# A change to a kernel

A Trainium2 kernel in raw Bass. Each change is traced through the code before it is run; then its result is given, and at the end why.

## The inputs

From the reference program:

~~~python
kernel_name = 'mk_xattn_ffn_d1_seqx_r8_43a415'
~~~

The reference program's inputs, by name, type and shape:

~~~text
x: float32 [128, 64, 128]
ctx_1024: float32 [128, 64, 128]
L0_xattn_Wq: float32 [128, 128]
L0_xattn_bq: float32 [128]
L0_xattn_Wk: float32 [128, 128]
L0_xattn_bk: float32 [128]
L0_xattn_Wv: float32 [128, 128]
L0_xattn_bv: float32 [128]
L0_xattn_Wo: float32 [128, 128]
L0_xattn_bo: float32 [128]
L0_ffn_Wr: float32 [8, 128]
L0_ffn_br: float32 [8]
L0_ffn_W1: float32 [8, 512, 128]
L0_ffn_b1: float32 [8, 512]
L0_ffn_W2: float32 [8, 128, 512]
L0_ffn_b2: float32 [8, 128]
~~~

## The kernel

This version passes the check below. Parts that the changes do not touch are left out, as marked.

~~~python
import concourse.bass as bass
from concourse import mybir
from contextlib import ExitStack
import numpy as np
P = 128
D = 128
SEQ = 64
BATCH = 128
TOK = BATCH * SEQ
NT = TOK // P
GT = 4
NG = NT // GT
GW = GT * P
H = 16
DK = D // H
HP = H // 2
E = 8
F = 512
FC = F // P
CAP = TOK + P
NB = TOK // P + E
PADS = NB - TOK // P
ROWS = E * CAP + PADS * P
KR = 4
RW = 2 * D + 4
ID = 2 * D
EPS = 1e-5
SCALE = float(1.0 / np.sqrt(np.float32(DK)))
C_ID, C_TRI, C_ONE, C_OB, C_JM, C_PREF, C_BASE, C_LIM, C_BLK, C_EPS, C_END = np.cumsum(
# ... lines 30 to 53 left out
        self.it, self.r, self.ring = it, r, ring
        self.n = it * ring + r
    def back(self, k):
        q, r = divmod(self.r - k, self.ring)
        return Step(self.it + q if q else self.it, r, self.ring)
def need(eng, sem, value):
    if not isinstance(value, int) or value > 0:
        eng.wait_ge(sem, value)
def steps(eng, first, last, ring, body, peel=0, tail=0):
    lo = -(-max(first, peel) // ring)
    hi = (last - tail) // ring
    for n in range(first, lo * ring):
        body(Step(n // ring, n % ring, ring))
    if hi - lo > 1:
        with eng.Fori(lo, hi) as it:
            for r in range(ring):
                body(Step(it, r, ring))
    else:
        hi = lo
    for n in range(hi * ring, last):
        body(Step(n // ring, n % ring, ring))
def build(nc, x, ctxT, wq, wk, wv, wo, bq, bk, bv, bo, wr, br, w1, b1, w2, b2, con, pad, ids, out):
    f32, i32 = mybir.dt.float32, mybir.dt.int32
    ALU, ACT, AX = mybir.AluOpType, mybir.ActivationFunctionType, mybir.AxisListType
    x_v = x.rearrange("(t p) d -> p t d", p=P)
    rows = nc.dram_tensor("rows", (ROWS, RW), f32).ap()
    ctx = ExitStack()
    with ctx:
        def sb(name, *shape, dt=f32):
            return ctx.enter_context(nc.sbuf_tensor(name, list(shape), dt))
        def sem(name):
            return ctx.enter_context(nc.semaphore(name))
        def sems(name, n):
            return [sem(f"{name}{i}") for i in range(n)]
        X = sb("X", P, NT, D)
        BIG = sb("BIG", P, 3 * TOK)
        QT = BIG[:, 0:TOK]
        KT = BIG[:, TOK:2 * TOK]
        V = BIG[:, 2 * TOK:3 * TOK]
        C = sb("C", P, C_END)
        ident, tri, ones = C[:, C_ID:C_ID + P], C[:, C_TRI:C_TRI + P], C[:, C_ONE:C_ONE + P]
        WQ, WK, WV, WO = (sb(n, P, D) for n in ("WQ", "WK", "WV", "WO"))
        BV, BO = sb("BV", P, D), sb("BO", P, D)
        BQK = sb("BQK", P, 2)
        WR, BR = sb("WR", P, E), sb("BR", P, E)
        STAT = sb("STAT", P, GT, 6)
        MS = sb("MS", P, 4, GT)
        MV = sb("MV", P, 2, 2, GT)
        SD = sb("SD", P, 2, GT)
        RSTD = sb("RSTD", P, GT)
        QS = sb("QS", P, KR, P)
        KJ = sb("KJ", P, KR, 2, 4, SEQ)
        KM = sb("KM", P, KR, 2, H, SEQ)
        SB = sb("SB", P, 2, H * SEQ)
        MX = sb("MX", P, 2, H)
        PT = sb("PT", P, 2, HP, P)
        XN = SB[:].rearrange("p r (t d) -> p (r t) d", d=D)[:, 0:2 * GT, :].rearrange("p (r t) d -> p r t d", r=2)
        XNT = SB[:, 1, :].rearrange("p (r w) -> p r w", r=2)
        CT = PT[:, 0].rearrange("p (r a) d -> p r (a d)", r=2)
        VP = sb("VP", P, 2, 2, HP, 32)
        RD = sb("RD", P, P)
        OT = sb("OT", P, 2, P)
        def big(at, *shape):
            n = int(np.prod(shape))
            v = BIG[:, at:at + n]
            if len(shape) == 2:
                v = v.rearrange("p (a b) -> p a b", a=shape[0])
            if len(shape) == 3:
                v = v.rearrange("p (a b c) -> p a b c", a=shape[0], b=shape[1])
            return v, at + n
        at = 0
        RG, at = big(at, 2, GT, RW)
        X1T, at = big(at, 2, GW)
        LG, at = big(at, GT, E)
        TOP, at = big(at, GT)
        HOT, at = big(at, 2, GT, E)
        PREF, at = big(at, GT, E)
        BASE, at = big(at, GT + 1, E)
        POS, at = big(at, GT, E)
        DEST, at = big(at, GT)
        PADR, at = big(at, RW)
        CMP, at = big(at, NB * E)
        TE, at = big(at, 6, E)
        TB, at = big(at, 4, NB)
        W2, at = big(at, E, FC, D)
        B1, at = big(at, E, FC)
        B2, at = big(at, E, D)
        W1, at = big(at, 4, F)
        RT, at = big(at, 4, RW)
        XT, at = big(at, 2, P)
        HT, at = big(at, 2, F)
        YO, at = big(at, 4, D)
        assert at <= 3 * TOK
        IDS = sb("IDS", P, NT, dt=i32)
        DESTI = sb("DESTI", P, 2, GT, dt=i32)
        TABI = sb("TABI", 1, 2, NB, dt=i32)
        CNTI = sb("CNTI", 1, E, dt=i32)
        PS = ctx.enter_context(nc.psum_tensor("PS", [P, 8 * 512], f32))
        def bank(k, n=1):
            return PS[:, 512 * k:512 * (k + n)]
        con_in, con2_in, w2_in = sem("con_in"), sem("con2_in"), sem("w2_in")
        x_in, ct_in = sems("x_in", 2), sems("ct_in", 2)
        stat_done, mv_done, sd_done, rstd_done, xn_done = (sem(n) for n in ("stat_done", "mv_done", "sd_done", "rstd_done", "xn_done"))
# ... lines 157 to 161 left out
        qs_in, km_in = sems("qs_in", KR), sems("km_in", KR)
        kj_done, vp_done = sem("kj_done"), sem("vp_done")
        s_done, mx_done, sub_done, exp_done = (sem(n) for n in ("s_done", "mx_done", "sub_done", "exp_done"))
        pt_done, pt_ready, od_done, rd_done, ot_ready = (sem(n) for n in ("pt_done", "pt_ready", "od_done", "rd_done", "ot_ready"))
        wo_done, x1_done = sem("wo_done"), sem("x1_done")
        half_done, gap_done, half2, gap2 = (sem(n) for n in ("half_done", "gap_done", "half2", "gap2"))
        stat2, mv2, sd2, rstd2, xn2 = (sem(n) for n in ("stat2", "mv2", "sd2", "rstd2", "xn2"))
        x1c_done, id_done, xt2_done, x1t_ready = (sem(n) for n in ("x1c_done", "id_done", "xt2_done", "x1t_ready"))
        lg_done, lg_ready, top_done, eq_done, pref_done, best_done, hot_done = (
            sem(n) for n in ("lg_done", "lg_ready", "top_done", "eq_done", "pref_done", "best_done", "hot_done"))
        rank_done, base_step, pos_done, posm_done, dest_done, desti_done = (
            sem(n) for n in ("rank_done", "base_step", "pos_done", "posm_done", "dest_done", "desti_done"))
        base_carry = sem("base_carry")
        routed, sent = sems("routed", 2), sem("sent")
        padr_in, pads_out, pad_out = sem("padr_in"), sem("pads_out"), sem("pad_out")
        cnt_ready, tab_step, tab_ready = sem("cnt_ready"), sem("tab_step"), sem("tab_ready")
        rt_in, w1_in, y_out = sems("rt_in", 4), sems("w1_in", 4), sems("y_out", 4)
        bx_done, bxt_ready, h_done, hb_done, h_ready = (sem(n) for n in ("bx_done", "bxt_ready", "h_done", "hb_done", "h_ready"))
# ... lines 180 to 182 left out
        def _(sp):
            for dst, src in ((C[:], con), (WQ[:], wq), (WK[:], wk), (WV[:], wv), (BQK[:, 0:1], bq),
                             (BQK[:, 1:2], bk), (WO[:], wo), (BV[:], bv), (BO[:], bo), (WR[:], wr),
                             (BR[:], br), (IDS[:], ids)):
                sp.dma_start(dst, src).then_inc(con_in, 16)
            def load_group(s):
                def go(before):
                    if before:
                        sp.wait_ge(stat_done, s.n - 1)
                    sp.dma_start(X[:, bass.ds(s.n * GT, GT), :], x_v[:, bass.ds(s.n * GT, GT), :]).then_inc(x_in[s.r], 16)
                    if before:
                        sp.wait_ge(v_done, s.n - 1)
                        sp.wait_ge(k_done, s.n - 1)
                    sp.dma_start(CT[:, s.r, :], ctxT[:, bass.ds(s.n * GW, GW)]).then_inc(ct_in[s.r], 16)
                go(not isinstance(s.n, int) or s.n >= 2)
            steps(sp, 0, NG, 2, load_group, peel=2)
            sp.wait_ge(q_kept, NG)
            sp.wait_ge(zeroed, 2)
            def spread(s):
                need(sp, s_done, s.n - KR + 1)
                sp.dma_start(QS[:, s.r, :], QT[:, bass.ds(s.n * P, P)]).then_inc(qs_in[s.r], 16)
                sp.wait_ge(kj_done, s.n + 1)
                for g in range(4):
                    r = slice(32 * g, 32 * g + 32)
                    sp.dma_start(KM[r, s.r, :, 4 * g:4 * g + 4, :], KJ[r, s.r]).then_inc(km_in[s.r], 16)
            steps(sp, 0, NT, KR, spread, peel=4)
            sp.wait_ge(vp_done, NT)
            for r in range(KR):
                sp.wait_ge(qs_in[r], 16 * (NT // KR))
            sp.dma_start(PADR[:], pad).then_inc(padr_in, 16)
            sp.dma_start(W2[:], w2).then_inc(w2_in, 16)
            sp.dma_start(B1[:], b1).then_inc(w2_in, 16)
            sp.dma_start(B2[:], b2).then_inc(w2_in, 16)
            sp.wait_ge(padr_in, 16)
            for k in range(PADS):
                sp.dma_start(rows[E * CAP + k * P:E * CAP + (k + 1) * P, :], PADR[:]).then_inc(pads_out, 16)
            sp.wait_ge(cnt_ready, 1)
            for e in range(E):
                end = sp.value_load(CNTI[0:1, e:e + 1], min_val=0, max_val=ROWS - P)
                sp.dma_start(rows[bass.ds(end, P), :], PADR[:]).then_inc(pads_out, 16)
            sp.wait_ge(tab_ready, 1)
            sp.wait_ge(pads_out, 16 * (PADS + E))
            for r in range(2):
                sp.wait_ge(routed[r], 16 * GT * (NG // 2))
            def load_block(s):
                row = sp.value_load(TABI[0:1, 0, bass.ds(s.n, 1)], min_val=0, max_val=ROWS - P)
                ex = sp.value_load(TABI[0:1, 1, bass.ds(s.n, 1)], min_val=0, max_val=E - 1)
                need(sp, h_done, s.n - 3)
                sp.dma_start(W1[:, s.r, :], w1[:, bass.ds(ex * F, F)]).then_inc(w1_in[s.r], 16)
                need(sp, y_out[s.r], 16 * s.it)
                sp.dma_start(RT[:, s.r, :], rows[bass.ds(row, P), :]).then_inc(rt_in[s.r], 16)
            steps(sp, 0, NB, 4, load_block, peel=4)
        @block.gpsimd
        def _(pool):
# ... lines 237 to 267 left out
            def route(s):
                need(pool, routed[s.r], 16 * GT * s.it)
                nc.gpsimd.tensor_copy(RG[:, s.r, :, ID:ID + 1].bitcast(i32), IDS[:, bass.ds(s.n * GT, GT)].unsqueeze(2)).then_inc(id_done, 1)
                pool.wait_ge(id_done, s.n + 1)
                pool.wait_ge(desti_done, s.n + 1)
                pool.wait_ge(x1c_done, s.n + 1)
                pool.sem_inc(sent, 1)
                for t in range(GT):
                    nc.gpsimd.indirect_dma_start(
                        out=rows, out_offset=bass.IndirectOffsetOnAxis(ap=DESTI[:, s.r, t:t + 1], axis=0),
                        in_=RG[:, s.r, t, :], in_offset=None, bounds_check=last_row, oob_is_err=False).then_inc(routed[s.r], 16)
            pool.wait_ge(x1_done, NT)
            for r in range(KR):
                pool.wait_ge(qs_in[r], 16 * (NT // KR))
            steps(pool, 0, NG, 2, route, peel=2)
            def home(s):
                pool.wait_ge(yo_ready, s.n + 1)
                pool.sem_inc(sent, 1)
                nc.gpsimd.indirect_dma_start(
                    out=out, out_offset=bass.IndirectOffsetOnAxis(ap=RT[:, s.r, ID:ID + 1].bitcast(i32), axis=0),
                    in_=YO[:, s.r, :], in_offset=None, bounds_check=last_token, oob_is_err=False).then_inc(y_out[s.r], 16)
            steps(pool, 0, NB, 4, home)
            for r in range(4):
                pool.wait_ge(y_out[r], 16 * (NB // 4))
        @block.scalar
        def _(act):
            act.wait_ge(con_in, 16 * 12)
            def root(s, mv, sd, rstd):
                need(act, rstd, s.n - 1)
                act.wait_ge(mv, s.n + 1)
                nc.scalar.activation(SD[:, s.r, :], MV[:, s.r, 1, :], ACT.Sqrt, bias=C[:, C_EPS:C_EPS + 1]).then_inc(sd, 1)
            def keep(t):
                whole = not isinstance(t.n, int)
                if whole or t.n < NG:
                    root(t, mv_done, sd_done, rstd_done)
# ... lines 303 to 327 left out
            for r in range(KR):
                act.wait_ge(qs_in[r], 16 * (NT // KR))
            def stage3(t):
                whole = not isinstance(t.n, int)
                if whole or t.n < NG:
                    root(t, mv2, sd2, rstd2)
                if not whole and t.n < 1:
                    return
                s = t.back(1)
                need(act, routed[s.r], 16 * GT * s.it)
                nc.scalar.copy(RG[:, s.r, :, D:2 * D], X[:, bass.ds(s.n * GT, GT), :]).then_inc(x1c_done, 1)
                act.wait_ge(xt2_done, s.n + 1)
                need(act, lg_done, s.n - 1)
                nc.scalar.copy(X1T[:, s.r, :], bank(s.r)).then_inc(x1t_ready, 1)
            steps(act, 0, NG + 1, 2, stage3, peel=4, tail=1)
            def ffn(s):
                if not (isinstance(s.n, int) and s.n >= NB):
                    act.wait_ge(bx_done, s.n + 1)
# ... lines 346 to 349 left out
                b = s.back(1)
                act.wait_ge(hb_done, b.n + 1)
                nc.scalar.activation(HT[:, b.r % 2, :], HT[:, b.r % 2, :], ACT.Relu).then_inc(h_ready, 1)
            act.wait_ge(lg_done, NG)
            steps(act, 0, NB + 1, 4, ffn, peel=4, tail=1)
        @block.vector
        def _(dve):
            dve.wait_ge(con_in, 16 * 12)
            dve.wait_ge(bo_mm, 1)
            nc.vector.tensor_tensor(BO[:], bank(0)[:, 0:D], BO[:], ALU.add).then_inc(bo_ready, 1)
            def moments(src, s, stat, half, gap, mv, done):
                n = s.n
                need(dve, half, n)
                need(dve, mv, n)
                for t in range(GT):
                    last = nc.vector.bn_stats(STAT[:, t, :], src(t))
                last.then_inc(stat, 1)
                dve.wait_ge(stat, n + 1)
                m0, m1, v0, v1 = (STAT[:, :, k] for k in (1, 4, 2, 5))
                nc.vector.tensor_tensor(MS[:, 0, :], m0, m1, ALU.add)
                nc.vector.tensor_tensor(MS[:, 1, :], v0, v1, ALU.add)
                nc.vector.tensor_tensor(MS[:, 2, :], m0, m1, ALU.subtract).then_inc(half, 1)
                dve.wait_ge(half, n + 1)
                need(dve, done, n - 1)
                nc.vector.tensor_scalar(MV[:, s.r, 0, :], MS[:, 0, :], 0.5, None, ALU.mult)
                nc.vector.scalar_tensor_tensor(MS[:, 3, :], MS[:, 2, :], 0.25, MS[:, 2, :], ALU.mult, ALU.mult).then_inc(gap, 1)
                dve.wait_ge(gap, n + 1)
                nc.vector.scalar_tensor_tensor(MV[:, s.r, 1, :], MS[:, 1, :], 1.0 / D, MS[:, 3, :], ALU.mult, ALU.add).then_inc(mv, 1)
            def normalise(src, dst, s, sd, rstd, done):
                n = s.n
                need(dve, done, n)
                dve.wait_ge(sd, n + 1)
                nc.vector.reciprocal(RSTD[:], SD[:, s.r, :]).then_inc(rstd, 1)
                dve.wait_ge(rstd, n + 1)
                for t in range(GT):
                    last = nc.vector.tensor_scalar(dst(t), src(t), MV[:, s.r, 0, t:t + 1], RSTD[:, t:t + 1], ALU.subtract, ALU.mult)
                last.then_inc(done, 1)
            def stage1(s):
                whole = not isinstance(s.n, int)
                if whole or s.n < NG:
                    dve.wait_ge(x_in[s.r], 16 * (s.it + 1))
                    xg = X[:, bass.ds(s.n * GT, GT), :]
                    moments(lambda t: xg[:, t, :], s, stat_done, half_done, gap_done, mv_done, xn_done)
                if whole or 1 <= s.n < NG + 1:
# ... lines 394 to 396 left out
                    normalise(lambda t: xb[:, t, :], lambda t: XN[:, b.r, t, :], b, sd_done, rstd_done, xn_done)
# ... lines 398 to 431 left out
            dve.wait_ge(vp_done, NT)
            dve.wait_ge(x1_done, NT)
            nc.vector.tensor_copy(BASE[:, 0, :], C[:, C_BASE:C_BASE + E]).then_inc(base_carry, 1)
            def stage3(s):
                whole = not isinstance(s.n, int)
                if whole or s.n < NG:
                    xg = X[:, bass.ds(s.n * GT, GT), :]
                    moments(lambda t: xg[:, t, :], s, stat2, half2, gap2, mv2, xn2)
                if whole or 1 <= s.n < NG + 1:
                    b = s.back(1)
                    need(dve, routed[b.r], 16 * GT * b.it)
                    xb = X[:, bass.ds(b.n * GT, GT), :]
                    normalise(lambda t: xb[:, t, :], lambda t: RG[:, b.r, t, 0:D], b, sd2, rstd2, xn2)
                if not whole and s.n < 2:
                    return
                b = s.back(2)
                bank_b = bank(2 + b.r)
                need(dve, dest_done, b.n)
                need(dve, desti_done, b.n)
                dve.wait_ge(lg_done, b.n + 1)
                nc.vector.tensor_tensor(LG[:], bank_b[:, 0:GT * E].rearrange("p (t e) -> p t e", e=E),
                                        BR[:].unsqueeze(1).to_broadcast([P, GT, E]), ALU.add).then_inc(lg_ready, 1)
                dve.wait_ge(lg_ready, b.n + 1)
                nc.vector.tensor_reduce(TOP[:], LG[:], axis=AX.X, op=ALU.max).then_inc(top_done, 1)
                dve.wait_ge(top_done, b.n + 1)
                nc.vector.tensor_tensor(PREF[:], LG[:], TOP[:].unsqueeze(2).to_broadcast([P, GT, E]), ALU.is_ge).then_inc(eq_done, 1)
                dve.wait_ge(eq_done, b.n + 1)
                nc.vector.tensor_tensor(LG[:], PREF[:], C[:, C_PREF:C_PREF + E].unsqueeze(1).to_broadcast([P, GT, E]), ALU.mult).then_inc(pref_done, 1)
                dve.wait_ge(pref_done, b.n + 1)
                nc.vector.tensor_reduce(TOP[:], LG[:], axis=AX.X, op=ALU.max).then_inc(best_done, 1)
                dve.wait_ge(best_done, b.n + 1)
                need(dve, rank_done, b.n - 1)
                nc.vector.tensor_tensor(HOT[:, b.r], LG[:], TOP[:].unsqueeze(2).to_broadcast([P, GT, E]), ALU.is_ge).then_inc(hot_done, 1)
                dve.wait_ge(hot_done, b.n + 1)
                dve.wait_ge(rank_done, b.n + 1)
                dve.wait_ge(base_carry, b.n + 1)
                bk = bank(4 + b.r)
                for t in range(GT):
                    nc.vector.tensor_tensor(BASE[:, t + 1, :], BASE[:, t, :], bk[:, 32 + t * E:32 + t * E + E], ALU.add).then_inc(base_step, 1)
                    dve.wait_ge(base_step, b.n * GT + t + 1)
                nc.vector.tensor_tensor(POS[:], bk[:, 0:32].rearrange("p (t e) -> p t e", e=E), BASE[:, 0:GT, :], ALU.add).then_inc(pos_done, 1)
                dve.wait_ge(pos_done, b.n + 1)
                nc.vector.tensor_copy(BASE[:, 0, :], BASE[:, GT, :]).then_inc(base_carry, 1)
                nc.vector.tensor_tensor(LG[:], POS[:], HOT[:, b.r], ALU.mult).then_inc(posm_done, 1)
                dve.wait_ge(posm_done, b.n + 1)
                nc.vector.tensor_reduce(DEST[:], LG[:], axis=AX.X, op=ALU.add).then_inc(dest_done, 1)
                dve.wait_ge(dest_done, b.n + 1)
                need(dve, routed[b.r], 16 * GT * b.it)
                nc.vector.tensor_copy(DESTI[:, b.r, :], DEST[:]).then_inc(desti_done, 1)
            steps(dve, 0, NG + 2, 2, stage3, peel=4, tail=2)
            dve.wait_ge(base_carry, NG + 1)
            nc.vector.tensor_copy(CNTI[:], BASE[0:1, 0, :]).then_inc(cnt_ready, 1)
            made = [0]
            def link(ins):
                made[0] += 1
                ins.then_inc(tab_step, 1)
                dve.wait_ge(tab_step, made[0])
            def row(k):
                return TE[0:1, k, :]
            link(nc.vector.tensor_tensor(row(0), BASE[0:1, 0, :], C[0:1, C_BASE:C_BASE + E], ALU.subtract))
# ... lines 492 to 514 left out
            def ffn(s):
# ... lines 516 to 524 left out
                if whole or s.n >= 1:
# ... lines 526 to 531 left out
                    dve.wait_ge(yx_done, b.n + 1)
                    nc.vector.tensor_tensor(YO[:, b.r, :], YO[:, b.r, :], RT[:, b.r, D:2 * D], ALU.add).then_inc(yo_ready, 1)
            steps(dve, 0, NB + 1, 4, ffn, peel=4, tail=1)
        @block.tensor
        def _(pe):
# ... lines 537 to 603 left out
            pe.wait_ge(sub_done, NT)
            pe.wait_ge(x1_done, NT)
            pe.wait_ge(pt_ready, NT)
            def stage3(s):
                whole = not isinstance(s.n, int)
                if whole or s.n < NG:
                    pe.wait_ge(xn2, s.n + 1)
                    need(pe, x1t_ready, s.n - 1)
                    for t in range(GT):
                        last = nc.tensor.transpose(bank(s.r)[:, t * P:(t + 1) * P], RG[:, s.r, t, 0:D], ident)
                    last.then_inc(xt2_done, 1)
                if whole or s.n >= 1:
                    b = s.back(1)
                    pe.wait_ge(hot_done, b.n + 1)
                    need(pe, pos_done, b.n - 1)
                    hot = HOT[:, b.r].rearrange("p t e -> p (t e)")
                    nc.tensor.matmul(bank(4 + b.r)[:, 0:32], tri, hot, start=True, stop=True)
                    nc.tensor.matmul(bank(4 + b.r)[:, 32:64], ones, hot, start=True, stop=True).then_inc(rank_done, 1)
                if whole or s.n < NG:
                    pe.wait_ge(x1t_ready, s.n + 1)
                    need(pe, lg_ready, s.n - 1)
                    for t in range(GT):
                        last = nc.tensor.matmul(bank(2 + s.r)[:, t * E:(t + 1) * E], X1T[:, s.r, t * P:(t + 1) * P], WR[:], start=True, stop=True)
                    last.then_inc(lg_done, 1)
            steps(pe, 0, NG + 1, 2, stage3, peel=4, tail=1)
            pe.wait_ge(w2_in, 48)
            pe.wait_ge(tab_ready, 1)
            def transpose_rows(s):
                whole = not isinstance(s.n, int)
                pe.wait_ge(rt_in[s.r], 16 * (s.it + 1))
                need(pe, bxt_ready, s.n - 1)
                nc.tensor.transpose(bank(s.r % 2)[:, 0:P], RT[:, s.r, 0:D], ident).then_inc(bx_done, 1)
            def ffn(s):
# ... lines 637 to 639 left out
                if whole or 1 <= s.n < NB + 1:
                    b = s.back(1)
                    pe.wait_ge(bxt_ready, b.n + 1)
                    pe.wait_ge(w1_in[b.r], 16 * (b.it + 1))
                    need(pe, hb_done, b.n - 1)
                    for c in range(FC):
                        last = nc.tensor.matmul(bank(2 + b.r % 2)[:, c * P:(c + 1) * P], W1[:, b.r, c * P:(c + 1) * P],
                                                XT[:, b.r % 2, :], start=True, stop=True)
                    last.then_inc(h_done, 1)
                if whole or s.n >= 2:
                    b = s.back(2)
# ... lines 651 to 653 left out
                    for c in range(FC):
                        w = W2[:, bass.ds(ex, 1), c, :].rearrange("p a d -> p (a d)")
                        last = nc.tensor.matmul(bank(4 + b.r % 2)[:, 0:D], HT[:, b.r % 2, c * P:(c + 1) * P], w,
                                                start=c == 0, stop=c == FC - 1)
                    last.then_inc(y_done, 1)
            steps(pe, 0, NB + 2, 4, ffn, peel=4, tail=2)
def kernel(x, ctx_1024, L0_xattn_Wq, L0_xattn_bq, L0_xattn_Wk, L0_xattn_bk, L0_xattn_Wv, L0_xattn_bv,
# ... lines 661 to 663 left out
    def lay(a):
        return np.ascontiguousarray(a)
# ... lines 666 to 683 left out
    args = [nc.dram_tensor("in_" + k, a.shape, mybir.dt.from_np(a.dtype), kind="ExternalInput").ap()
            for k, a in arrays.items()]
    out = nc.dram_tensor("out", (TOK, D), mybir.dt.float32, kind="ExternalOutput").ap()
# ... lines 687 to 690 left out
~~~

## The check

Each version is built for the chip and then run in the instruction-level simulator with its race detector on. The run must end, and the outputs must be finite and agree with the reference within bounds. A version can fail by a data race, a semaphore race, a deadlock, NaN or inf, wrong values, a read of memory that it has not written, or a refusal by the build. The simulator fills memory that was never written with NaN and refuses most reads of bytes that still belong to an earlier tile. The race detector takes semaphore waits and drains, with what follows from them, as order. Queue order serves between TensorE's matmuls and transposes, except in the row-tile case below; on another engine it does not order a compute instruction's write after an earlier compute instruction's read, whatever the distance. It also counts as data races, when nothing orders them, two engines on one PSUM bank and 32-partition quadrant, reads included; two matmuls from different row tiles of one tiling mode into one bank and quadrant; and two Pool instructions in which different Q7 cores both read or both write the same 16 partitions, the cores being counted from each operand's start partition. A wait on an engine's compute instruction covers its earlier compute instructions. Most reads of SBUF or PSUM bytes last written under another tensor's name are refused, padding included.

## Change 1, to the kernel above

~~~diff
--- before.py
+++ after.py
@@ -22,6 +22,9 @@
 PADS = NB - TOK // P
 ROWS = E * CAP + PADS * P
 KR = 4
+ST = 4 * GT
+NS = NT // ST
+RR = 8
 RW = 2 * D + 4
 ID = 2 * D
 EPS = 1e-5
@@ -122,30 +125,36 @@
                 v = v.rearrange("p (a b c) -> p a b c", a=shape[0], b=shape[1])
             return v, at + n
         at = 0
-        RG, at = big(at, 2, GT, RW)
-        X1T, at = big(at, 2, GW)
-        LG, at = big(at, GT, E)
-        TOP, at = big(at, GT)
-        HOT, at = big(at, 2, GT, E)
-        PREF, at = big(at, GT, E)
-        BASE, at = big(at, GT + 1, E)
-        POS, at = big(at, GT, E)
-        DEST, at = big(at, GT)
+        RG, at = big(at, NT, RW)
+        X1T, at = big(at, ST * P)
+        STAT2, at = big(at, ST, 6)
+        MS2, at = big(at, 4, ST)
+        MV2, at = big(at, 1, 2, ST)
+        SD2, at = big(at, 1, ST)
+        RSTD2, at = big(at, ST)
+        LG, at = big(at, ST, E)
+        TOP, at = big(at, ST)
+        HOT, at = big(at, ST + 1, E)
+        PREF, at = big(at, ST, E)
+        BASE, at = big(at, E)
+        POS, at = big(at, ST + 1, E)
+        DEST, at = big(at, ST)
         PADR, at = big(at, RW)
         CMP, at = big(at, NB * E)
         TE, at = big(at, 6, E)
         TB, at = big(at, 4, NB)
-        W2, at = big(at, E, FC, D)
         B1, at = big(at, E, FC)
         B2, at = big(at, E, D)
-        W1, at = big(at, 4, F)
-        RT, at = big(at, 4, RW)
+        RT, at = big(at, RR, RW)
         XT, at = big(at, 2, P)
-        HT, at = big(at, 2, F)
-        YO, at = big(at, 4, D)
+        km = KM[:].rearrange("p r b h k -> p (r b h k)")
+        W2 = km[:, E * F:2 * E * F].rearrange("p (e c d) -> p e c d", e=E, c=FC)
+        HT = SB[:, 0, :].rearrange("p (r f) -> p r f", r=2)
+        YO = SB[:, 1, :].rearrange("p (r d) -> p r d", r=RR)
+        W1S = PT[:].rearrange("p r a b -> p (r a b)").rearrange("p (r f) -> p r f", r=4)
         assert at <= 3 * TOK
         IDS = sb("IDS", P, NT, dt=i32)
-        DESTI = sb("DESTI", P, 2, GT, dt=i32)
+        DESTI = sb("DESTI", P, 2, ST, dt=i32)
         TABI = sb("TABI", 1, 2, NB, dt=i32)
         CNTI = sb("CNTI", 1, E, dt=i32)
         PS = ctx.enter_context(nc.psum_tensor("PS", [P, 8 * 512], f32))
@@ -169,13 +178,14 @@
         x1c_done, id_done, xt2_done, x1t_ready = (sem(n) for n in ("x1c_done", "id_done", "xt2_done", "x1t_ready"))
         lg_done, lg_ready, top_done, eq_done, pref_done, best_done, hot_done = (
             sem(n) for n in ("lg_done", "lg_ready", "top_done", "eq_done", "pref_done", "best_done", "hot_done"))
-        rank_done, base_step, pos_done, posm_done, dest_done, desti_done = (
+        rank_done, base_first, pos_done, posm_done, dest_done, desti_done = (
             sem(n) for n in ("rank_done", "base_step", "pos_done", "posm_done", "dest_done", "desti_done"))
         base_carry = sem("base_carry")
-        routed, sent = sems("routed", 2), sem("sent")
+        routed, sent = sem("routed"), sem("sent")
         padr_in, pads_out, pad_out = sem("padr_in"), sem("pads_out"), sem("pad_out")
         cnt_ready, tab_step, tab_ready = sem("cnt_ready"), sem("tab_step"), sem("tab_ready")
-        rt_in, w1_in, y_out = sems("rt_in", 4), sems("w1_in", 4), sems("y_out", 4)
+        rt_in, w1_in, y_out = sems("rt_in", RR), sems("w1_in", 4), sems("y_out", RR)
+        w1_all = sem("w1_all")
         bx_done, bxt_ready, h_done, hb_done, h_ready = (sem(n) for n in ("bx_done", "bxt_ready", "h_done", "hb_done", "h_ready"))
         y_done, yx_done, yo_ready = sem("y_done"), sem("yx_done"), sem("yo_ready")
         block = ctx.enter_context(nc.Block())
@@ -206,32 +216,38 @@
                     r = slice(32 * g, 32 * g + 32)
                     sp.dma_start(KM[r, s.r, :, 4 * g:4 * g + 4, :], KJ[r, s.r]).then_inc(km_in[s.r], 16)
             steps(sp, 0, NT, KR, spread, peel=4)
+            sp.wait_ge(s_done, NT)
+            sp.dma_start(km[:, 0:E * F], w1).then_inc(w1_all, 16)
+            sp.dma_start(W2, w2).then_inc(w2_in, 16)
             sp.wait_ge(vp_done, NT)
             for r in range(KR):
                 sp.wait_ge(qs_in[r], 16 * (NT // KR))
             sp.dma_start(PADR[:], pad).then_inc(padr_in, 16)
-            sp.dma_start(W2[:], w2).then_inc(w2_in, 16)
             sp.dma_start(B1[:], b1).then_inc(w2_in, 16)
             sp.dma_start(B2[:], b2).then_inc(w2_in, 16)
             sp.wait_ge(padr_in, 16)
             for k in range(PADS):
                 sp.dma_start(rows[E * CAP + k * P:E * CAP + (k + 1) * P, :], PADR[:]).then_inc(pads_out, 16)
             sp.wait_ge(cnt_ready, 1)
-            for e in range(E):
+            for e in range(E // 2):
                 end = sp.value_load(CNTI[0:1, e:e + 1], min_val=0, max_val=ROWS - P)
                 sp.dma_start(rows[bass.ds(end, P), :], PADR[:]).then_inc(pads_out, 16)
             sp.wait_ge(tab_ready, 1)
+            sp.wait_ge(w1_all, 16)
             sp.wait_ge(pads_out, 16 * (PADS + E))
-            for r in range(2):
-                sp.wait_ge(routed[r], 16 * GT * (NG // 2))
+            sp.wait_ge(routed, 16 * NT)
             def load_block(s):
-                row = sp.value_load(TABI[0:1, 0, bass.ds(s.n, 1)], min_val=0, max_val=ROWS - P)
-                ex = sp.value_load(TABI[0:1, 1, bass.ds(s.n, 1)], min_val=0, max_val=E - 1)
-                need(sp, h_done, s.n - 3)
-                sp.dma_start(W1[:, s.r, :], w1[:, bass.ds(ex * F, F)]).then_inc(w1_in[s.r], 16)
-                need(sp, y_out[s.r], 16 * s.it)
-                sp.dma_start(RT[:, s.r, :], rows[bass.ds(row, P), :]).then_inc(rt_in[s.r], 16)
-            steps(sp, 0, NB, 4, load_block, peel=4)
+                whole = not isinstance(s.n, int)
+                if whole or s.n < NB:
+                    row = sp.value_load(TABI[0:1, 0, bass.ds(s.n, 1)], min_val=0, max_val=ROWS - P)
+                    need(sp, y_out[s.r], 16 * s.it)
+                    sp.dma_start(RT[:, s.r, :], rows[bass.ds(row, P), :]).then_inc(rt_in[s.r], 16)
+                if whole or s.n >= 3:
+                    b = s.back(3)
+                    ex = sp.value_load(TABI[0:1, 1, bass.ds(b.n, 1)], min_val=0, max_val=E - 1)
+                    need(sp, h_done, b.n - 3)
+                    sp.dma_start(W1S[:, b.r % 4, :], km[:, bass.ds(ex * F, F)]).then_inc(w1_in[b.r % 4], 16)
+            steps(sp, 0, NB + 3, RR, load_block, peel=RR, tail=3)
         @block.gpsimd
         def _(pool):
             nc.gpsimd.memset(KM[:], 0.0).then_inc(zeroed, 1)
@@ -265,41 +281,45 @@
                     last.then_inc(vp_done, 1)
             steps(pool, 0, NT + 3, KR, masks, peel=8, tail=3)
             last_row, last_token = pool.to_reg(ROWS - 1), pool.to_reg(TOK - 1)
+            pool.wait_ge(x1_done, NT)
+            for r in range(KR):
+                pool.wait_ge(qs_in[r], 16 * (NT // KR))
+            nc.gpsimd.tensor_copy(RG[:, :, ID:ID + 1].bitcast(i32), IDS[:].unsqueeze(2)).then_inc(id_done, 1)
+            pool.wait_ge(id_done, 1)
             def route(s):
-                need(pool, routed[s.r], 16 * GT * s.it)
-                nc.gpsimd.tensor_copy(RG[:, s.r, :, ID:ID + 1].bitcast(i32), IDS[:, bass.ds(s.n * GT, GT)].unsqueeze(2)).then_inc(id_done, 1)
-                pool.wait_ge(id_done, s.n + 1)
+                need(pool, routed, 16 * ST * (s.n - 1))
+                pool.wait_ge(dest_done, s.n + 1)
+                nc.gpsimd.tensor_copy(DESTI[:, s.r, :], DEST[:]).then_inc(desti_done, 1)
                 pool.wait_ge(desti_done, s.n + 1)
                 pool.wait_ge(x1c_done, s.n + 1)
                 pool.sem_inc(sent, 1)
-                for t in range(GT):
+                for t in range(ST):
+                    at = s.n * ST + t
                     nc.gpsimd.indirect_dma_start(
                         out=rows, out_offset=bass.IndirectOffsetOnAxis(ap=DESTI[:, s.r, t:t + 1], axis=0),
-                        in_=RG[:, s.r, t, :], in_offset=None, bounds_check=last_row, oob_is_err=False).then_inc(routed[s.r], 16)
-            pool.wait_ge(x1_done, NT)
-            for r in range(KR):
-                pool.wait_ge(qs_in[r], 16 * (NT // KR))
-            steps(pool, 0, NG, 2, route, peel=2)
+                        in_=RG[:, bass.ds(at, 1), :].rearrange("p a w -> p (a w)"), in_offset=None,
+                        bounds_check=last_row, oob_is_err=False).then_inc(routed, 16)
+            steps(pool, 0, NS, 2, route, peel=2)
             def home(s):
                 pool.wait_ge(yo_ready, s.n + 1)
                 pool.sem_inc(sent, 1)
                 nc.gpsimd.indirect_dma_start(
                     out=out, out_offset=bass.IndirectOffsetOnAxis(ap=RT[:, s.r, ID:ID + 1].bitcast(i32), axis=0),
                     in_=YO[:, s.r, :], in_offset=None, bounds_check=last_token, oob_is_err=False).then_inc(y_out[s.r], 16)
-            steps(pool, 0, NB, 4, home)
-            for r in range(4):
-                pool.wait_ge(y_out[r], 16 * (NB // 4))
+            steps(pool, 0, NB, RR, home)
+            for r in range(RR):
+                pool.wait_ge(y_out[r], 16 * (NB // RR))
         @block.scalar
         def _(act):
             act.wait_ge(con_in, 16 * 12)
-            def root(s, mv, sd, rstd):
-                need(act, rstd, s.n - 1)
+            def root(s, dst, src, mv, sd, rstd):
+                need(act, rstd, s.n + 1 - s.ring)
                 act.wait_ge(mv, s.n + 1)
-                nc.scalar.activation(SD[:, s.r, :], MV[:, s.r, 1, :], ACT.Sqrt, bias=C[:, C_EPS:C_EPS + 1]).then_inc(sd, 1)
+                nc.scalar.activation(dst[:, s.r, :], src[:, s.r, 1, :], ACT.Sqrt, bias=C[:, C_EPS:C_EPS + 1]).then_inc(sd, 1)
             def keep(t):
                 whole = not isinstance(t.n, int)
                 if whole or t.n < NG:
-                    root(t, mv_done, sd_done, rstd_done)
+                    root(t, SD, MV, mv_done, sd_done, rstd_done)
                 if not whole and t.n < 1:
                     return
                 s = t.back(1)
@@ -327,19 +347,14 @@
             act.wait_ge(x1_done, NT)
             for r in range(KR):
                 act.wait_ge(qs_in[r], 16 * (NT // KR))
-            def stage3(t):
-                whole = not isinstance(t.n, int)
-                if whole or t.n < NG:
-                    root(t, mv2, sd2, rstd2)
-                if not whole and t.n < 1:
-                    return
-                s = t.back(1)
-                need(act, routed[s.r], 16 * GT * s.it)
-                nc.scalar.copy(RG[:, s.r, :, D:2 * D], X[:, bass.ds(s.n * GT, GT), :]).then_inc(x1c_done, 1)
-                act.wait_ge(xt2_done, s.n + 1)
-                need(act, lg_done, s.n - 1)
-                nc.scalar.copy(X1T[:, s.r, :], bank(s.r)).then_inc(x1t_ready, 1)
-            steps(act, 0, NG + 1, 2, stage3, peel=4, tail=1)
+            def stage3(s):
+                root(s, SD2, MV2, mv2, sd2, rstd2)
+                nc.scalar.copy(RG[:, bass.ds(s.n * ST, ST), D:2 * D], X[:, bass.ds(s.n * ST, ST), :]).then_inc(x1c_done, 1)
+                need(act, lg_done, s.n)
+                for j in range(4):
+                    act.wait_ge(xt2_done, s.n * 4 + j + 1)
+                    nc.scalar.copy(X1T[:, j * GW:(j + 1) * GW], bank(j)).then_inc(x1t_ready, 1)
+            steps(act, 0, NS, 1, stage3, peel=1)
             def ffn(s):
                 if not (isinstance(s.n, int) and s.n >= NB):
                     act.wait_ge(bx_done, s.n + 1)
@@ -350,51 +365,58 @@
                 b = s.back(1)
                 act.wait_ge(hb_done, b.n + 1)
                 nc.scalar.activation(HT[:, b.r % 2, :], HT[:, b.r % 2, :], ACT.Relu).then_inc(h_ready, 1)
-            act.wait_ge(lg_done, NG)
+            act.wait_ge(padr_in, 16)
+            act.wait_ge(cnt_ready, 1)
+            for e in range(E // 2, E):
+                end = act.value_load(CNTI[0:1, e:e + 1], min_val=0, max_val=ROWS - P)
+                act.dma_start(rows[bass.ds(end, P), :], PADR[:]).then_inc(pads_out, 16)
+            act.wait_ge(lg_done, NS)
             steps(act, 0, NB + 1, 4, ffn, peel=4, tail=1)
         @block.vector
         def _(dve):
             dve.wait_ge(con_in, 16 * 12)
             dve.wait_ge(bo_mm, 1)
             nc.vector.tensor_tensor(BO[:], bank(0)[:, 0:D], BO[:], ALU.add).then_inc(bo_ready, 1)
-            def moments(src, s, stat, half, gap, mv, done):
+            def moments(src, s, tiles, bufs, stat, half, gap, mv, done):
                 n = s.n
+                st, ms, mvs, _ = bufs
                 need(dve, half, n)
                 need(dve, mv, n)
-                for t in range(GT):
-                    last = nc.vector.bn_stats(STAT[:, t, :], src(t))
+                for t in range(tiles):
+                    last = nc.vector.bn_stats(st[:, t, :], src(t))
                 last.then_inc(stat, 1)
                 dve.wait_ge(stat, n + 1)
-                m0, m1, v0, v1 = (STAT[:, :, k] for k in (1, 4, 2, 5))
-                nc.vector.tensor_tensor(MS[:, 0, :], m0, m1, ALU.add)
-                nc.vector.tensor_tensor(MS[:, 1, :], v0, v1, ALU.add)
-                nc.vector.tensor_tensor(MS[:, 2, :], m0, m1, ALU.subtract).then_inc(half, 1)
+                m0, m1, v0, v1 = (st[:, :, k] for k in (1, 4, 2, 5))
+                nc.vector.tensor_tensor(ms[:, 0, :], m0, m1, ALU.add)
+                nc.vector.tensor_tensor(ms[:, 1, :], v0, v1, ALU.add)
+                nc.vector.tensor_tensor(ms[:, 2, :], m0, m1, ALU.subtract).then_inc(half, 1)
                 dve.wait_ge(half, n + 1)
-                need(dve, done, n - 1)
-                nc.vector.tensor_scalar(MV[:, s.r, 0, :], MS[:, 0, :], 0.5, None, ALU.mult)
-                nc.vector.scalar_tensor_tensor(MS[:, 3, :], MS[:, 2, :], 0.25, MS[:, 2, :], ALU.mult, ALU.mult).then_inc(gap, 1)
+                need(dve, done, n + 1 - s.ring)
+                nc.vector.tensor_scalar(mvs[:, s.r, 0, :], ms[:, 0, :], 0.5, None, ALU.mult)
+                nc.vector.scalar_tensor_tensor(ms[:, 3, :], ms[:, 2, :], 0.25, ms[:, 2, :], ALU.mult, ALU.mult).then_inc(gap, 1)
                 dve.wait_ge(gap, n + 1)
-                nc.vector.scalar_tensor_tensor(MV[:, s.r, 1, :], MS[:, 1, :], 1.0 / D, MS[:, 3, :], ALU.mult, ALU.add).then_inc(mv, 1)
-            def normalise(src, dst, s, sd, rstd, done):
+                nc.vector.scalar_tensor_tensor(mvs[:, s.r, 1, :], ms[:, 1, :], 1.0 / D, ms[:, 3, :], ALU.mult, ALU.add).then_inc(mv, 1)
+            def normalise(src, dst, s, tiles, bufs, root, sd, rstd, done):
                 n = s.n
+                _, _, mvs, inv = bufs
                 need(dve, done, n)
                 dve.wait_ge(sd, n + 1)
-                nc.vector.reciprocal(RSTD[:], SD[:, s.r, :]).then_inc(rstd, 1)
+                nc.vector.reciprocal(inv[:], root[:, s.r, :]).then_inc(rstd, 1)
                 dve.wait_ge(rstd, n + 1)
-                for t in range(GT):
-                    last = nc.vector.tensor_scalar(dst(t), src(t), MV[:, s.r, 0, t:t + 1], RSTD[:, t:t + 1], ALU.subtract, ALU.mult)
+                for t in range(tiles):
+                    last = nc.vector.tensor_scalar(dst(t), src(t), mvs[:, s.r, 0, t:t + 1], inv[:, t:t + 1], ALU.subtract, ALU.mult)
                 last.then_inc(done, 1)
             def stage1(s):
                 whole = not isinstance(s.n, int)
                 if whole or s.n < NG:
                     dve.wait_ge(x_in[s.r], 16 * (s.it + 1))
                     xg = X[:, bass.ds(s.n * GT, GT), :]
-                    moments(lambda t: xg[:, t, :], s, stat_done, half_done, gap_done, mv_done, xn_done)
+                    moments(lambda t: xg[:, t, :], s, GT, (STAT, MS, MV, RSTD), stat_done, half_done, gap_done, mv_done, xn_done)
                 if whole or 1 <= s.n < NG + 1:
                     b = s.back(1)
                     need(dve, xt_done, b.n - 1)
                     xb = X[:, bass.ds(b.n * GT, GT), :]
-                    normalise(lambda t: xb[:, t, :], lambda t: XN[:, b.r, t, :], b, sd_done, rstd_done, xn_done)
+                    normalise(lambda t: xb[:, t, :], lambda t: XN[:, b.r, t, :], b, GT, (STAT, MS, MV, RSTD), SD, sd_done, rstd_done, xn_done)
                 if not whole and s.n < 2:
                     return
                 b = s.back(2)
@@ -431,56 +453,50 @@
                 dve.wait_ge(qs_in[r], 16 * (NT // KR))
             dve.wait_ge(vp_done, NT)
             dve.wait_ge(x1_done, NT)
-            nc.vector.tensor_copy(BASE[:, 0, :], C[:, C_BASE:C_BASE + E]).then_inc(base_carry, 1)
+            nc.vector.memset(HOT[:, ST, :], 0.0).then_inc(base_first, 1)
+            nc.vector.tensor_copy(BASE[:], C[:, C_BASE:C_BASE + E]).then_inc(base_carry, 1)
             def stage3(s):
                 whole = not isinstance(s.n, int)
-                if whole or s.n < NG:
-                    xg = X[:, bass.ds(s.n * GT, GT), :]
-                    moments(lambda t: xg[:, t, :], s, stat2, half2, gap2, mv2, xn2)
-                if whole or 1 <= s.n < NG + 1:
-                    b = s.back(1)
-                    need(dve, routed[b.r], 16 * GT * b.it)
-                    xb = X[:, bass.ds(b.n * GT, GT), :]
-                    normalise(lambda t: xb[:, t, :], lambda t: RG[:, b.r, t, 0:D], b, sd2, rstd2, xn2)
-                if not whole and s.n < 2:
-                    return
-                b = s.back(2)
-                bank_b = bank(2 + b.r)
-                need(dve, dest_done, b.n)
-                need(dve, desti_done, b.n)
-                dve.wait_ge(lg_done, b.n + 1)
-                nc.vector.tensor_tensor(LG[:], bank_b[:, 0:GT * E].rearrange("p (t e) -> p t e", e=E),
-                                        BR[:].unsqueeze(1).to_broadcast([P, GT, E]), ALU.add).then_inc(lg_ready, 1)
-                dve.wait_ge(lg_ready, b.n + 1)
-                nc.vector.tensor_reduce(TOP[:], LG[:], axis=AX.X, op=ALU.max).then_inc(top_done, 1)
-                dve.wait_ge(top_done, b.n + 1)
-                nc.vector.tensor_tensor(PREF[:], LG[:], TOP[:].unsqueeze(2).to_broadcast([P, GT, E]), ALU.is_ge).then_inc(eq_done, 1)
-                dve.wait_ge(eq_done, b.n + 1)
-                nc.vector.tensor_tensor(LG[:], PREF[:], C[:, C_PREF:C_PREF + E].unsqueeze(1).to_broadcast([P, GT, E]), ALU.mult).then_inc(pref_done, 1)
-                dve.wait_ge(pref_done, b.n + 1)
-                nc.vector.tensor_reduce(TOP[:], LG[:], axis=AX.X, op=ALU.max).then_inc(best_done, 1)
-                dve.wait_ge(best_done, b.n + 1)
-                need(dve, rank_done, b.n - 1)
-                nc.vector.tensor_tensor(HOT[:, b.r], LG[:], TOP[:].unsqueeze(2).to_broadcast([P, GT, E]), ALU.is_ge).then_inc(hot_done, 1)
-                dve.wait_ge(hot_done, b.n + 1)
-                dve.wait_ge(rank_done, b.n + 1)
-                dve.wait_ge(base_carry, b.n + 1)
-                bk = bank(4 + b.r)
-                for t in range(GT):
-                    nc.vector.tensor_tensor(BASE[:, t + 1, :], BASE[:, t, :], bk[:, 32 + t * E:32 + t * E + E], ALU.add).then_inc(base_step, 1)
-                    dve.wait_ge(base_step, b.n * GT + t + 1)
-                nc.vector.tensor_tensor(POS[:], bk[:, 0:32].rearrange("p (t e) -> p t e", e=E), BASE[:, 0:GT, :], ALU.add).then_inc(pos_done, 1)
-                dve.wait_ge(pos_done, b.n + 1)
-                nc.vector.tensor_copy(BASE[:, 0, :], BASE[:, GT, :]).then_inc(base_carry, 1)
-                nc.vector.tensor_tensor(LG[:], POS[:], HOT[:, b.r], ALU.mult).then_inc(posm_done, 1)
-                dve.wait_ge(posm_done, b.n + 1)
-                nc.vector.tensor_reduce(DEST[:], LG[:], axis=AX.X, op=ALU.add).then_inc(dest_done, 1)
-                dve.wait_ge(dest_done, b.n + 1)
-                need(dve, routed[b.r], 16 * GT * b.it)
-                nc.vector.tensor_copy(DESTI[:, b.r, :], DEST[:]).then_inc(desti_done, 1)
-            steps(dve, 0, NG + 2, 2, stage3, peel=4, tail=2)
-            dve.wait_ge(base_carry, NG + 1)
-            nc.vector.tensor_copy(CNTI[:], BASE[0:1, 0, :]).then_inc(cnt_ready, 1)
+                bufs = (STAT2, MS2, MV2, RSTD2)
+                if whole or s.n < NS:
+                    xg = X[:, bass.ds(s.n * ST, ST), :]
+                    moments(lambda t: xg[:, t, :], s, ST, bufs, stat2, half2, gap2, mv2, xn2)
+                b = s.back(1)
+                if whole or s.n >= 1:
+                    need(dve, dest_done, b.n)
+                    need(dve, desti_done, b.n)
+                    dve.wait_ge(lg_done, b.n + 1)
+                    nc.vector.tensor_tensor(LG[:], bank(5)[:, 0:ST * E].rearrange("p (t e) -> p t e", e=E),
+                                            BR[:].unsqueeze(1).to_broadcast([P, ST, E]), ALU.add).then_inc(lg_ready, 1)
+                    dve.wait_ge(lg_ready, b.n + 1)
+                    nc.vector.tensor_reduce(TOP[:], LG[:], axis=AX.X, op=ALU.max).then_inc(top_done, 1)
+                    dve.wait_ge(top_done, b.n + 1)
+                    nc.vector.tensor_tensor(PREF[:], LG[:], TOP[:].unsqueeze(2).to_broadcast([P, ST, E]), ALU.is_ge).then_inc(eq_done, 1)
+                    dve.wait_ge(eq_done, b.n + 1)
+                    nc.vector.tensor_tensor(LG[:], PREF[:], C[:, C_PREF:C_PREF + E].unsqueeze(1).to_broadcast([P, ST, E]), ALU.mult).then_inc(pref_done, 1)
+                    dve.wait_ge(pref_done, b.n + 1)
+                    nc.vector.tensor_reduce(TOP[:], LG[:], axis=AX.X, op=ALU.max).then_inc(best_done, 1)
+                    dve.wait_ge(best_done, b.n + 1)
+                    need(dve, rank_done, b.n)
+                    nc.vector.tensor_tensor(HOT[:, 0:ST, :], LG[:], TOP[:].unsqueeze(2).to_broadcast([P, ST, E]), ALU.is_ge).then_inc(hot_done, 1)
+                if whole or s.n < NS:
+                    xg = X[:, bass.ds(s.n * ST, ST), :]
+                    rg = RG[:, bass.ds(s.n * ST, ST), :]
+                    normalise(lambda t: xg[:, t, :], lambda t: rg[:, t, 0:D], s, ST, bufs, SD2, sd2, rstd2, xn2)
+                if whole or s.n >= 1:
+                    dve.wait_ge(rank_done, b.n + 1)
+                    dve.wait_ge(base_carry, b.n + 1)
+                    dve.wait_ge(hot_done, b.n + 1)
+                    nc.vector.tensor_tensor(POS[:], bank(4)[:, 0:(ST + 1) * E].rearrange("p (t e) -> p t e", e=E),
+                                            BASE[:].unsqueeze(1).to_broadcast([P, ST + 1, E]), ALU.add).then_inc(pos_done, 1)
+                    dve.wait_ge(pos_done, b.n + 1)
+                    nc.vector.tensor_copy(BASE[:], POS[:, ST, :]).then_inc(base_carry, 1)
+                    nc.vector.tensor_tensor(LG[:], POS[:, 0:ST, :], HOT[:, 0:ST, :], ALU.mult).then_inc(posm_done, 1)
+                    dve.wait_ge(posm_done, b.n + 1)
+                    nc.vector.tensor_reduce(DEST[:], LG[:], axis=AX.X, op=ALU.add).then_inc(dest_done, 1)
+            steps(dve, 0, NS + 1, 1, stage3, peel=1, tail=1)
+            dve.wait_ge(base_carry, NS + 1)
+            nc.vector.tensor_copy(CNTI[:], BASE[0:1, :]).then_inc(cnt_ready, 1)
             made = [0]
             def link(ins):
                 made[0] += 1
@@ -488,7 +504,7 @@
                 dve.wait_ge(tab_step, made[0])
             def row(k):
                 return TE[0:1, k, :]
-            link(nc.vector.tensor_tensor(row(0), BASE[0:1, 0, :], C[0:1, C_BASE:C_BASE + E], ALU.subtract))
+            link(nc.vector.tensor_tensor(row(0), BASE[0:1, :], C[0:1, C_BASE:C_BASE + E], ALU.subtract))
             cm = CMP[0:1, 0:E * NT].rearrange("p (e m) -> p e m", e=E)
             link(nc.vector.tensor_tensor(cm, row(0).unsqueeze(2).to_broadcast([1, E, NT]),
                                          C[0:1, C_LIM:C_LIM + NT].unsqueeze(1).to_broadcast([1, E, NT]), ALU.is_gt))
@@ -531,7 +547,7 @@
                                             B2[:, bass.ds(exb, 1), :].rearrange("p a c -> p (a c)"), ALU.add).then_inc(yx_done, 1)
                     dve.wait_ge(yx_done, b.n + 1)
                     nc.vector.tensor_tensor(YO[:, b.r, :], YO[:, b.r, :], RT[:, b.r, D:2 * D], ALU.add).then_inc(yo_ready, 1)
-            steps(dve, 0, NB + 1, 4, ffn, peel=4, tail=1)
+            steps(dve, 0, NB + 1, RR, ffn, peel=RR, tail=1)
         @block.tensor
         def _(pe):
             pe.wait_ge(con_in, 16 * 12)
@@ -604,28 +620,33 @@
             pe.wait_ge(sub_done, NT)
             pe.wait_ge(x1_done, NT)
             pe.wait_ge(pt_ready, NT)
+            pe.wait_ge(base_first, 1)
             def stage3(s):
                 whole = not isinstance(s.n, int)
-                if whole or s.n < NG:
-                    pe.wait_ge(xn2, s.n + 1)
-                    need(pe, x1t_ready, s.n - 1)
-                    for t in range(GT):
-                        last = nc.tensor.transpose(bank(s.r)[:, t * P:(t + 1) * P], RG[:, s.r, t, 0:D], ident)
-                    last.then_inc(xt2_done, 1)
                 if whole or s.n >= 1:
                     b = s.back(1)
                     pe.wait_ge(hot_done, b.n + 1)
-                    need(pe, pos_done, b.n - 1)
-                    hot = HOT[:, b.r].rearrange("p t e -> p (t e)")
-                    nc.tensor.matmul(bank(4 + b.r)[:, 0:32], tri, hot, start=True, stop=True)
-                    nc.tensor.matmul(bank(4 + b.r)[:, 32:64], ones, hot, start=True, stop=True).then_inc(rank_done, 1)
-                if whole or s.n < NG:
-                    pe.wait_ge(x1t_ready, s.n + 1)
-                    need(pe, lg_ready, s.n - 1)
-                    for t in range(GT):
-                        last = nc.tensor.matmul(bank(2 + s.r)[:, t * E:(t + 1) * E], X1T[:, s.r, t * P:(t + 1) * P], WR[:], start=True, stop=True)
+                    need(pe, pos_done, b.n)
+                    sums = bank(4)[:, 0:(ST + 1) * E]
+                    nc.tensor.matmul(sums, tri, HOT[:].rearrange("p t e -> p (t e)"), start=True, stop=False)
+                    for t in range(ST):
+                        last = nc.tensor.matmul(sums[:, (t + 1) * E:].rearrange("p (t e) -> p t e", e=E), ones,
+                                                HOT[:, t:t + 1, :].to_broadcast([P, ST - t, E]), start=False, stop=t == ST - 1)
+                    last.then_inc(rank_done, 1)
+                if whole or s.n < NS:
+                    pe.wait_ge(xn2, s.n + 1)
+                    for j in range(4):
+                        need(pe, x1t_ready, s.n * 4 - 3 + j)
+                        for t in range(GT):
+                            last = nc.tensor.transpose(bank(j)[:, t * P:(t + 1) * P], RG[:, s.n * ST + j * GT + t, 0:D], ident)
+                        last.then_inc(xt2_done, 1)
+                    need(pe, lg_ready, s.n)
+                    for t in range(ST):
+                        if t % GT == 0:
+                            pe.wait_ge(x1t_ready, s.n * 4 + t // GT + 1)
+                        last = nc.tensor.matmul(bank(5)[:, t * E:(t + 1) * E], X1T[:, t * P:(t + 1) * P], WR[:], start=True, stop=True)
                     last.then_inc(lg_done, 1)
-            steps(pe, 0, NG + 1, 2, stage3, peel=4, tail=1)
+            steps(pe, 0, NS + 1, NS, stage3)
             pe.wait_ge(w2_in, 48)
             pe.wait_ge(tab_ready, 1)
             def transpose_rows(s):
@@ -640,10 +661,10 @@
                 if whole or 1 <= s.n < NB + 1:
                     b = s.back(1)
                     pe.wait_ge(bxt_ready, b.n + 1)
-                    pe.wait_ge(w1_in[b.r], 16 * (b.it + 1))
+                    pe.wait_ge(w1_in[b.r % 4], 16 * (2 * b.it + b.r // 4 + 1))
                     need(pe, hb_done, b.n - 1)
                     for c in range(FC):
-                        last = nc.tensor.matmul(bank(2 + b.r % 2)[:, c * P:(c + 1) * P], W1[:, b.r, c * P:(c + 1) * P],
+                        last = nc.tensor.matmul(bank(2 + b.r % 2)[:, c * P:(c + 1) * P], W1S[:, b.r % 4, c * P:(c + 1) * P],
                                                 XT[:, b.r % 2, :], start=True, stop=True)
                     last.then_inc(h_done, 1)
                 if whole or s.n >= 2:
@@ -656,7 +677,7 @@
                         last = nc.tensor.matmul(bank(4 + b.r % 2)[:, 0:D], HT[:, b.r % 2, c * P:(c + 1) * P], w,
                                                 start=c == 0, stop=c == FC - 1)
                     last.then_inc(y_done, 1)
-            steps(pe, 0, NB + 2, 4, ffn, peel=4, tail=2)
+            steps(pe, 0, NB + 2, RR, ffn, peel=RR, tail=2)
 def kernel(x, ctx_1024, L0_xattn_Wq, L0_xattn_bq, L0_xattn_Wk, L0_xattn_bk, L0_xattn_Wv, L0_xattn_bv,
            L0_xattn_Wo, L0_xattn_bo, L0_ffn_Wr, L0_ffn_br, L0_ffn_W1, L0_ffn_b1, L0_ffn_W2, L0_ffn_b2):
     import concourse.bacc as bacc
~~~

### Trace

1. Hunks in order.
- Constants: ST=16, NS=4, RR=8 (NT=64, NG=16, NB=72).
- BIG layout: RG holds all NT tiles; STAT2, MS2, MV2, SD2, RSTD2 move into BIG. W1 and W2 move into KM (`km`), HT and YO into SB, W1S into PT. DESTI is [P,2,16].
- Semaphores: `routed` becomes a single one, `base_first` replaces `base_step`, rt_in and y_out get 8 each, and `w1_all` is new.
- sp: w1 and w2 are loaded after s_done; half of the pad DMAs remain; W1S is copied from km; the ring is 8.
- pool: one id copy, DESTI written on Pool, 16 scatters per step.
- act: `root` takes buffers, stage3 runs on ring 1, and four pad DMAs are issued.
- dve: moments and normalise take buffers; stage3 works on 16 tiles; BASE is [P,E].
- pe: rank sums accumulate in bank 4, logits go to bank 5, transposes to banks 0-3, FFN ring 8.

2. Space in BIG, with 3*TOK = 24576 words. RW=260. RG = 16640; X1T 2048 gives 18688; STAT2 96 gives 18784; MS2 64 gives 18848; MV2 32 gives 18880; SD2 16 and RSTD2 16 give 18912. LG 128 gives 19040; TOP 16 gives 19056; HOT 136 gives 19192; PREF 128 gives 19320; BASE 8 gives 19328; POS 136 gives 19464; DEST 16 gives 19480; PADR 260 gives 19740. CMP 576 gives 20316; TE 48 gives 20364; TB 288 gives 20652; B1 32 gives 20684; B2 1024 gives 21708; RT 2080 gives 23788; XT 256 gives 24044. The assert holds. `big(at, 1, 2, ST)` and `big(at, 1, ST)` rearrange with a=1, which is legal. Outside BIG only DESTI grows, by 96 bytes; the sum of the rest cannot be formed.

3. Aliases outside BIG. KM per partition is 4*2*16*64 = 8192 words; E*F = 4096, so w1 takes words 0..4095 and W2 4096..8191, which fits exactly. SB is 2*1024: HT = 2*512 and YO = 8*128 both fit. PT is 2*8*128 = 2048 = 4*512 for W1S. Names: views of KM, SB and PT are of the same tensors, so the rule on another tensor's name does not arise.

4. Is KM free when w1 lands? The lines are `sp.wait_ge(s_done, NT)` and then the DMA. KM is read by the score matmuls on PE, which s_done presumably marks, since `spread` reuses QS and KM under `need(sp, s_done, s.n - KR + 1)`. KM is written by the memset (`zeroed`, waited for 2) and by km_in DMAs, which PE must have waited for before the scores. SP sees s_done at 64, and through it km_in. `spread` itself rewrites a KM slot at s.n after s_done >= s.n-3, i.e. step s.n-4 finished, so that guard covers KM reads as well. This closes.

5. SB for HT and YO. HT is written by DVE in ffn (hb_done, partly unseen) after DVE's stage3. SB is read in softmax by ACT (exp) and by PE or DVE; PE waits sub_done at NT. DVE waits x1_done at NT before stage3, and x1 follows wo, ot, od, pt_ready, pt_done and exp_done, so all softmax uses of SB precede it. PT for W1S: read by PE for od; SP's copy comes after `routed` at 16*NT, which follows Pool's x1_done wait. SB and PT are therefore quiet.

6. RG covers 16640 words, over QT, KT and the start of V (16384..). Later buffers lie in V. Writers of RG: Pool's id copy after x1_done and qs_in; ACT's copy after x1_done and the qs_in waits; DVE's normalise after qs_in, vp_done and x1_done. KT readers are the KJ producers (kj_done), and spread waits for kj_done. V readers are the vp producers on Pool. ACT writes RG words 0..16639; tile 63 reaches V. ACT has no vp_done wait printed, but x1_done at 64 implies od at 64, which needs VP from vp_done. ACT's X1T lies in V too and follows the same chain. SP's B1 and B2 come after vp_done. PADR at 19480 lies in V and comes after vp_done. PADR spans other tiles of V only.

7. Pool's id copy: RG[:, :, 256:257] bitcast against IDS [P,64] unsqueezed, shape [P,64,1] on both sides. Both tensors have the same dtype width. `id_done` reaches 1 and Pool waits 1. Columns 257..259 of RG: the scatter reads `RG[:, bass.ds(at,1), :]`, all 260 words. Who writes 257..259? In this code nobody printed. In the old code the scatter read `RG[:, s.r, t, :]` with the same columns unwritten under RG; they hold old QT/KT/V bytes of the same tensor BIG, written at stage 1. QT, KT and V are filled over all TOK columns, so those bytes are finite and belong to the tensor BIG. Closed.

8. Pool route(s), ring 2. s=0: the need value is -16*16, skipped. `dest_done` >= 1, copy DEST to DESTI[:,0,:], desti_done=1, wait, x1c_done >= 1, 16 scatters on routed. s=1: the need is 0, skipped. s=2: needs 256, which is step 0's scatters. Can step 1's scatters help meet 256 before step 0's finish? Step 0 gives 256 and step 1 another 256. At that time both may be in flight, so routed >= 256 can be met by a mixture: the wait does not prove step 0 complete. The Trainium skill's DMA page warns of exactly this: two DMAs in flight on one semaphore let the count fill early.

9. What does that wait guard? DESTI[:,0,:] is rewritten at s=2 while step 0's scatter may still read it as offsets. Steps 0 and 1 are issued without any intervening `routed` wait: route(0) ends at its 16 scatters, and route(1) has need value 0. So when Pool waits `routed >= 256`, the 32 DMAs in flight total 512. Is there other order? Does another wait separate them: step 1 waits dest_done >= 2, DVE's batch 1, which needs `need(dve, desti_done, b.n)` only, not routed. Thus nothing else orders step 0's completion.

10. Is the reading of offsets complete at issue? Indirect descriptors are generated by Pool's Q7s, and the skill says one such DMA is a Pool instruction's generation followed by transfer; it does not say when offsets are consumed. If a scatter's offsets count as read on the Pool queue, queue order does not order a write after an earlier read there. The old code had per-slot semaphores `routed[s.r]`, with `need(routed[s.r], 16*GT*s.it)` before each slot reuse, where all earlier increments on that semaphore come from that slot.

11. Does the check call this a race on the semaphore? In the old route, slot r's semaphore at a wait of 64*it had only those increments issued, so the count was exact. Here, at s=2, the value 256 is reachable by increments of step 0 or step 1. This is a wait that different increments can meet. Yet an increment of one issuing queue might be treated as cumulative by the simulator. The passing code bears on this: `con_in` has twelve DMAs but is waited for the total; `pads_out` is waited for the total; `w2_in` 48 is the total; `km_in[s.r]` gets four per slot, waited in unseen lines. `routed[s.r]` took GT increments between waits, and the waits were for totals issued so far. Every printed DMA wait in the passing code is on a total. The new wait at s=2 is the first partial one: 256 of 512.

12. Also `pads_out` now gets increments from two engines, SP and ACT: 8 pads and 4 from SP, 4 from ACT, total 16*(8+8), and SP waits for the total. No partial wait, so no ambiguity. ACT's value_load on CNTI follows cnt_ready; PADR is ready by padr_in; SP's E//2 and ACT's rest cover 0..7. Pad rows against scatters to `rows`: the end blocks start past the counted rows, disjoint from destinations, as before. The overlap of one block of 128 rows with the next expert's region is bounded by CAP = TOK + P.

13. w1_in in load_block: slot b.r%4, one DMA per block. Step n=3 loads block 0, 4 loads 1. W1S reuse: block 4 needs h_done >= 1, so block 0 is consumed. PE waits 16*(2*it + r//4 + 1): block 5 (r=5, it=0) waits 32 on w1_in[1], correct; block 8 waits 48. The next increment on w1_in[0] (block 4) is issued only after h_done >= 1, which follows PE's wait, so these waits are totals. Deadlock check: RT slot r at n=8 needs y_out[0] >= 16, i.e. block 0 home; at that point W1S copies up to block 4 (n=7) are issued, and block 0 can finish. Good.

14. PE rank sums in bank 4: first matmul start over 136 columns with HOT[16]=0, then for each t ones*HOT[t] into slots t+1..16 with start=False. The start sets the bits over the 136 columns, so the rest add; slot 16 gets the total. Bank 5 has its own group for logits, each start=True at disjoint columns, nothing accumulating. Bank 4 reuse follows `need(pe, pos_done, b.n)`, and bank 5 `lg_ready`. HOT rewriting follows rank_done >= b.n.

15. DVE order for s=1: moments(1), logits 0, HOT 0, normalise(1), POS 0. PE s=1: waits hot_done 1, ranks, then xn2 >= 2, transposes. ACT s=1: mv2, sd2 waits, then `lg_done` >= 1, then copies. No cycle: DVE's sd2 >= 2 needs ACT's root(1), which follows its s=0 copies, fed by PE s=0. PE's x1t_ready need at s=1, j=0: 1; that copy is done. Moments at n=1 needs mv 1, and done >= 1 with ring 1, met by normalise(0).

16. Weighing: values, space and ring counts hold. The remaining fault is in `need(pool, routed, 16 * ST * (s.n - 1))` at s=2 and s=3, met by any mixture of two steps' scatters sharing one semaphore. It is structural on every schedule that runs route(2), as a semaphore ambiguity; as a data race it would appear on DESTI[:,0,:]. The forecast is a semaphore race, with passing still possible if the increments of one queue count as ordered.

Verdict before the run: it fails with a semaphore race (chance of passing: 32 in 100).

### Result

The version failed with a semaphore race.

~~~text
SemaphoreRace: Pool (I-1226) waits for semaphore $172 routed >= 256, which can be met by Pool (I-1188) (incremented it to 16), Pool (I-1189) (incremented it to 32), Pool (I-1190) (incremented it to 48), Pool (I-1191) (incremented it to 64), Pool (I-1192) (incremented it to 80), Pool (I-1193) (incremented it to 96), Pool (I-1194) (incremented it to 112), Pool (I-1195) (incremented it to 128), Pool (I-1196) (incremented it to 144), Pool (I-1197) (incremented it to 160), Pool (I-1198) (incremented it to 176), Pool (I-1199) (incremented it to 192), Pool (I-1200) (incremented it to 208), Pool (I-1201) (incremented it to 224), Pool (I-1202) (incremented it to 240), Pool (I-1203) (incremented it to 256) and also by Pool (I-1209) (incremented it to 272), Pool (I-1210) (incremented it to 288), Pool (I-1211) (incremented it to 304), Pool (I-1212) (incremented it to 320), Pool (I-1213) (incremented
~~~

## Trying a fix

Steps 8, 9 and 16 found it: I-1226 is step 2's wait `routed >= 256`; I-1188 to I-1203 are step 0's sixteen scatters, and I-1209 onward step 1's, where the message is cut. Each `DESTI` slot needs its own count, which keeps two steps in flight.

~~~diff
--- before.py
+++ after.py
@@ -182,5 +182,5 @@
             sem(n) for n in ("rank_done", "base_step", "pos_done", "posm_done", "dest_done", "desti_done"))
         base_carry = sem("base_carry")
-        routed, sent = sem("routed"), sem("sent")
+        routed, sent = sems("routed", 2), sem("sent")
         padr_in, pads_out, pad_out = sem("padr_in"), sem("pads_out"), sem("pad_out")
         cnt_ready, tab_step, tab_ready = sem("cnt_ready"), sem("tab_step"), sem("tab_ready")
@@ -236,5 +236,6 @@
             sp.wait_ge(w1_all, 16)
             sp.wait_ge(pads_out, 16 * (PADS + E))
-            sp.wait_ge(routed, 16 * NT)
+            for r in range(2):
+                sp.wait_ge(routed[r], 16 * ST * (NS // 2))
             def load_block(s):
                 whole = not isinstance(s.n, int)
@@ -288,5 +289,5 @@
             pool.wait_ge(id_done, 1)
             def route(s):
-                need(pool, routed, 16 * ST * (s.n - 1))
+                need(pool, routed[s.r], 16 * ST * s.it)
                 pool.wait_ge(dest_done, s.n + 1)
                 nc.gpsimd.tensor_copy(DESTI[:, s.r, :], DEST[:]).then_inc(desti_done, 1)
@@ -299,5 +300,5 @@
                         out=rows, out_offset=bass.IndirectOffsetOnAxis(ap=DESTI[:, s.r, t:t + 1], axis=0),
                         in_=RG[:, bass.ds(at, 1), :].rearrange("p a w -> p (a w)"), in_offset=None,
-                        bounds_check=last_row, oob_is_err=False).then_inc(routed, 16)
+                        bounds_check=last_row, oob_is_err=False).then_inc(routed[s.r], 16)
             steps(pool, 0, NS, 2, route, peel=2)
             def home(s):
~~~

At steps 2 and 3 the wait is for 256 on the slot's own semaphore, where only that slot's first sixteen scatters have been issued; the next increments follow the wait. SP waits for 512 on each, both totals. One semaphore is added. The other printed DMA waits are totals or have reuse ordered behind them. The risk is a second fault in the large FFN part, which this run never reached, partly in left-out lines. Chance of passing: 69 in 100.

The patched version passed the check.

The pass confirms the cause: the patch cures the fault with one count per `DESTI` slot; it was not run on a chip. Two steps still overlap; only the change's single `routed` semaphore goes. "Each `DESTI` slot needs its own count" is too strong: one semaphore would do with a wait for `16 * ST * s.n`, losing that overlap. "Which this run never reached" is not shown by the message.

## Why change 1 failed

The Trainium skill's DMA page asks for one semaphore per in-flight slot. The earlier `routed[s.r]` gave that.

On a chip the wait could pass early. Whether the rewrite then harms offsets still being read is unclear.

The trace in hindsight. Steps 8 and 9 decided it. Step 15 is wrong in one detail: ACT does not wait on `sd2`. `root` waits on `rstd2` and `mv2` and increments `sd2`; the absence of a cycle still holds, since `rstd2` >= 1 comes from normalise(0). Step 1's "half of the pad DMAs" holds only for the loop over `E`: SP keeps 12 of 16, as step 12 counts. Step 6 is wrong that ACT writes `RG` words 0 to 16639: its copy fills only columns `D:2 * D` of each tile; the ordering argument does not change. Step 11's doubt, whether one queue's increments count as cumulative, is settled by the message: they do not. Step 10's doubt, when the offsets are read, stays open, and so does step 16's data race on `DESTI[:,0,:]`, which no run shows. The patched version's pass does not settle either, since its wait is exact. Step 4 rested on left-out lines: `s_done` "presumably" marks the score matmuls, and PE's `km_in` wait is unseen. Step 5's softmax chain is partly unseen too.

To carry over. When per-slot DMA semaphores are merged into one, compare each wait's value with the total of increments that may already be issued there; a value below that total names no particular DMA, unless the rest are ordered after those it counts.
